# A change to a kernel

A Trainium2 kernel in raw Bass. Each change is traced through the code before it is run; then its result is given, and at the end why.

## The inputs

The reference program's inputs, by name, type and shape:

~~~text
x: float32 [4, 512, 128]
ctx_1024: float32 [4, 77, 128]
mask_BxSxS2_ff1: float32 [4, 512, 77]
mask_BxS2_bf0: bool [4, 77]
mask_BxS2_bf1: bool [4, 77]
g_xattn: float32 [4]
g_ffn: float32 [4]
L0_xattn_Wq: float32 [128, 128]
L0_xattn_bq: float32 [128]
L0_xattn_Wk: float32 [128, 128]
L0_xattn_bk: float32 [128]
L0_xattn_Wv: float32 [128, 128]
L0_xattn_bv: float32 [128]
L0_ffn_W_fc: float32 [512, 128]
L0_ffn_ln_w: float32 [512]
L0_ffn_ln_b: float32 [512]
L0_ffn_W_proj: float32 [128, 512]
L1_xattn_Wq: float32 [128, 128]
L1_xattn_bq: float32 [128]
L1_xattn_Wk: float32 [128, 128]
L1_xattn_bk: float32 [128]
L1_xattn_Wv: float32 [128, 128]
L1_xattn_bv: float32 [128]
L1_xattn_Wo: float32 [128, 128]
L1_xattn_bo: float32 [128]
L1_xattn_logit_scale: float32 [16]
L1_xattn_bias_table: float32 [257, 16]
L1_ffn_gate_w: float32 [128, 64]
L1_ffn_gate_b: float32 [64]
L1_ffn_w1: float32 [64, 128, 512]
L1_ffn_b1: float32 [64, 512]
L1_ffn_w2: float32 [64, 512, 128]
L1_ffn_b2: float32 [64, 128]
L2_xattn_ln_x_g: float32 [128]
L2_xattn_ln_x_b: float32 [128]
L2_xattn_ln_l_g: float32 [128]
L2_xattn_ln_l_b: float32 [128]
L2_xattn_qn_g: float32 [64]
L2_xattn_kn_g: float32 [64]
L2_xattn_Wq: float32 [128, 1024]
L2_xattn_Wkv: float32 [128, 2048]
L2_xattn_Wout: float32 [1024, 128]
L2_xattn_bout: float32 [128]
L2_ffn_router_w: float32 [128, 8]
L2_ffn_w1: float32 [8, 128, 352]
L2_ffn_v1: float32 [8, 128, 352]
L2_ffn_w2: float32 [8, 352, 128]
L2_ffn_bias: float32 [128]
L3_xattn_Wq: float32 [128, 128]
L3_xattn_Wk: float32 [128, 128]
L3_xattn_Wv: float32 [128, 128]
L3_xattn_Wo: float32 [128, 128]
L3_xattn_q_norm_w: float32 [8]
L3_xattn_k_norm_w: float32 [8]
L3_ffn_Wg: float32 [16, 128]
L3_ffn_We_gate: float32 [16, 64, 128]
L3_ffn_We_up: float32 [16, 64, 128]
L3_ffn_We_down: float32 [16, 128, 64]
L3_ffn_Ws_gate: float32 [256, 128]
L3_ffn_Ws_up: float32 [256, 128]
L3_ffn_Ws_down: float32 [128, 256]
L3_ffn_Wsg: float32 [1, 128]
~~~

## The kernel

This version passes the check below. Parts that the changes do not touch are left out, as marked.

~~~python
from contextlib import ExitStack, contextmanager
import concourse.bass as bass
import numpy as np
from concourse import mybir
F32 = mybir.dt.float32
BF16 = mybir.dt.bfloat16
I32 = mybir.dt.int32
U32 = mybir.dt.uint32
ALU = mybir.AluOpType
ACT = mybir.ActivationFunctionType
AX = mybir.AxisListType
B, S, D = 4, 512, 128
T = B * S
P = 128
# ... lines 15 to 17 left out
H, DH = 16, 8
QUAD, HQ = 4, 4
ROWS = HQ * SK
CH = 3
CR = -(-ROWS // CH)
NEG = -131072.0
LN_EPS = 1e-5
# ... lines 25 to 32 left out
    def sem(self, name):
        if self.phases:
            self.phases[-1].append(self.nc.alloc_semaphore(name))
            return self.phases[-1][-1]
        return self.ctx.enter_context(self.nc.semaphore(name))
# ... lines 38 to 47 left out
    c.xT = c.keep("xT", [P, T])
    c.xn = c.keep("xn", [P, T])
    c.center = c.keep("center", [P, P])
    c.mean = c.keep("mean", [P, P])
# ... lines 52 to 61 left out
    c.gates = c.keep("gates", [P, 8])
    loaded, got, x_in = c.sem("shared_loaded"), c.sem("shared_cast"), c.sem("x_loaded")
# ... lines 64 to 77 left out
        def _(act):
            act.wait_ge(loaded, 12 * 16)
            nc.scalar.activation(c.gates[:, :], c.gates[:, :], ACT.Tanh).then_inc(got, 1)
        @block.vector
        def _(dve):
            dve.wait_ge(loaded, 12 * 16)
            nc.vector.tensor_copy(c.identb[:, :], c.ident[:, :]).then_inc(got, 1)
            nc.vector.tensor_copy(c.sel[:, :], c.self[:, :]).then_inc(got, 1)
            nc.vector.memset(c.onesb[:, :], 1.0).then_inc(got, 1)
            nc.vector.tensor_reduce(c.quadmask[:, :], c.headmask[:, :].rearrange("p (g h) -> p h g", g=QUAD),
                                    AX.X, ALU.add).then_inc(got, 1)
            dve.wait_ge(got, 5)
def layer_norm(c, name, pieces, loads=None, scratch=None, eps=LN_EPS):
# ... lines 91 to 93 left out
    with ExitStack() as ctx, c.phase():
        cen = ctx.enter_context(nc.psum_tensor(name + "_cen", [P, 4, 512], F32))
        var = ctx.enter_context(nc.psum_tensor(name + "_var", [P, 4, 512], F32))
        if scratch is None:
            scratch = ctx.enter_context(nc.sbuf_tensor(name + "_scratch", [P, 6, 512], F32))
        sq, lnv, rstd = scratch[:, 0:2, :], scratch[:, 2:4, :], scratch[:, 4:6, :]
        centred, squared, var_ready, logged, rstd_ready, normed, shifted = (
            c.sem(f"{name}_{s}") for s in ("centred", "squared", "var_ready", "logged", "rstd_ready", "normed", "shifted"))
# ... lines 102 to 104 left out
                def _(sp):
                    loads(sp)
            @block.tensor
            def _(pe):
                def variance(i):
                    w = pieces[i][2]
                    pe.wait_ge(squared, i + 1)
                    nc.tensor.matmul(var[:, i % 4, :w], c.mean[:, :], sq[:, i % 2, :w],
                                     start=True, stop=True).then_inc(var_ready, 1)
# ... lines 114 to 162 left out
def norm_x(c, name, loads=None, scratch=None):
    layer_norm(c, name, [(c.xT[:, s:s + S], c.xn[:, s:s + S], S) for s in range(0, T, S)], loads, scratch)
# ... lines 165 to 169 left out
        self.loaded = c.sem("f0_loaded")
    def load(self, sp):
        for dst, src in ((self.fc, "F0_W1"), (self.proj, "F0_W2"), (self.ln, "F0_ln")):
# ... lines 173 to 182 left out
        def ps(n, shape):
            return ctx.enter_context(nc.psum_tensor(f"{name}_{n}", shape, F32))
        def sem(n):
            return c.sem(f"{name}_{n}")
# ... lines 187 to 190 left out
        sq, lnv, rstd = (sb(n, [P, 2, S]) for n in ("sq", "lnv", "rstd"))
        h, hs = sb("h", [P, RING, S]), sb("hs", [P, RING, S])
        hp, hq, hsum = sb("hp", [P, S]), sb("hq", [P, S]), sb("hsum", [P, 2, S])
        sp_, sq_, ssum = sb("sp", [P, S]), sb("sqq", [P, S]), sb("ssum", [P, 2, S])
# ... lines 195 to 199 left out
        (centred, squared, var_ready, logged, rstd_ready, normed) = (
            sem(n) for n in ("centred", "squared", "var_ready", "logged", "rstd_ready", "normed"))
# ... lines 202 to 314 left out
                def normal(b):
                    dve.wait_ge(rstd_ready, b + 1)
                    nc.vector.tensor_tensor(c.xn[:, tokens(b)], CY[:, b, :], rstd[:, b % 2, :],
                                            ALU.mult).then_inc(normed, 1)
                def variance(b):
                    dve.wait_ge(mu_sq, b + 1)
                    nc.vector.scalar_tensor_tensor(out=v[:, b, :], in0=MM[:, 1, :], scalar=1.0 / NJ, in1=mu2[:, :],
                                                   op0=ALU.mult, op1=ALU.subtract).then_inc(var_made, 1)
# ... lines 323 to 410 left out
class Router:
    def __init__(self, c, ctx, name, E, weight, bias=None):
        self.c, self.name, self.E, self.weight, self.bias = c, name, E, weight, bias
        self.w = ctx.enter_context(c.nc.sbuf_tensor(name + "_w", [P, E], F32))
        self.bb = ctx.enter_context(c.nc.sbuf_tensor(name + "_bb", [P, E], F32))
        self.loaded = c.sem(name + "_loaded")
# ... lines 417 to 421 left out
    nc, name, E, w, bb, loaded = c.nc, router.name, router.E, router.w, router.bb, router.loaded
# ... lines 423 to 432 left out
        nload = 32 if router.bias else 16
# ... lines 434 to 437 left out
            def _(pe):
                pe.wait_ge(loaded, nload)
                for t in range(TILES):
                    mm = nc.tensor.matmul(L[:, t * E:(t + 1) * E], c.xn[:, t * P:(t + 1) * P], w[:, :],
                                          start=True, stop=True)
                mm.then_inc(logits, 1)
            @block.scalar
            def _(act):
                if softmax:
                    nc.scalar.preload_act_table_set(LOG_EXP)
                    act.wait_ge(made, 2)
                    nc.scalar.activation(e[:, :, :], s[:, :, :], ACT.Exp).then_inc(exped, 1)
# ... lines 450 to 508 left out
def sorted_glu_moe(c, name, gate):
    nc, d = c.nc, c.dram
    E, F, FP, K, NJ = 8, 352, 384, 2, 3
    NT = T * K // P + E - 1
    NTP = 40
    FETCH, SEND, AHEAD = 8, 4, 6
    with ExitStack() as whole, c.phase():
        def sem(n):
            return c.sem(f"{name}_{n}")
# ... lines 518 to 526 left out
            bias = sb("bias", [P, 2])
            src, dest = sb("src", [P, NTP], U32), sb("dest", [P, NTP], U32)
# ... lines 529 to 572 left out
                    sem(n) for n in ("centred", "squared", "var_ready", "logged", "rstd_ready", "normed"))
# ... lines 574 to 592 left out
                        def variance(b):
                            pe.wait_ge(squared, b + 1)
                            if b >= 2:
                                pe.wait_ge(logged, b - 1)
                            nc.tensor.matmul(VAR[:, b % 2, :], c.mean[:, :], sq[:, b % 2, :], start=True,
                                             stop=True).then_inc(var_ready, 1)
# ... lines 599 to 643 left out
                        def square(b):
                            act.wait_ge(centred, b + 1)
                            if b >= 2:
                                act.wait_ge(var_ready, b - 1)
                            nc.scalar.activation(sq[:, b % 2, :], CEN[:, b, :], ACT.Square).then_inc(squared, 1)
# ... lines 649 to 684 left out
                        def normal(b):
                            dve.wait_ge(rstd_ready, b + 1)
                            nc.vector.tensor_tensor(c.xn[:, tokens(b)], CEN[:, b, :], rstd[:, b % 2, :],
                                                    ALU.mult).then_inc(normed, 1)
# ... lines 689 to 849 left out
                def _(sp):
                    gather(sp, 0)
# ... lines 852 to 1017 left out
        self.gate, self.up, self.down = (sb(n, [P, 10, P]) for n in ("Wg", "Wu", "Wd"))
        self.router, self.shared = sb("Wr", [P, 16]), sb("wsg", [P, P])
        self.pair = sb("pair", [48, 8, P])
        self.loaded = c.sem("f3_loaded")
    def load(self, sp):
        d = self.c.dram
        for dst, src in ((self.gate[:, :, :], "F3_Wg"), (self.up[:, :, :], "F3_Wu"), (self.down[:, :, :], "F3_Wd"),
                         (self.router[:, :], "F3_router"), (self.shared[:, :], "F3_Wsg")):
# ... lines 1026 to 1036 left out
        def ps(n, shape):
            return ctx.enter_context(nc.psum_tensor(f"{name}_{n}", shape, F32))
        def sem(n):
            return c.sem(f"{name}_{n}")
        Wg, Wu, Wd, wr, wsg, pair = (weights.gate, weights.up, weights.down, weights.router, weights.shared,
                                     weights.pair)
        sq, lnv, rstd = (sb(n, [P, 2, S]) for n in ("sq", "lnv", "rstd"))
# ... lines 1044 to 1046 left out
        dif, th, wk = sb("dif", [P, QT]), sb("th", [P, QT]), sb("wk", [P, 2, QT])
# ... lines 1048 to 1056 left out
        (centred, squared, var_ready, logged, rstd_ready, normed, pair_made) = (
            sem(n) for n in ("centred", "squared", "var_ready", "logged", "rstd_ready", "normed", "pair_made"))
# ... lines 1059 to 1070 left out
            def _(sp):
                for b in range(B):
                    sp.wait_ge(x_updated, b + 1)
                    sp.dma_start(out[:, tokens(b)], c.xT[:, tokens(b)]).then_inc(stored, 16)
                sp.wait_ge(stored, 16 * B)
            @block.tensor
            def _(pe):
                def variance(b):
                    pe.wait_ge(squared, b + 1)
                    if b >= 2:
                        pe.wait_ge(logged, b - 1)
                    nc.tensor.matmul(BP[:, b % 2, :], c.mean[:, :], sq[:, b % 2, :], start=True,
                                     stop=True).then_inc(var_ready, 1)
# ... lines 1084 to 1192 left out
                def normal(b):
                    dve.wait_ge(rstd_ready, b + 1)
                    nc.vector.tensor_tensor(c.xn[:, tokens(b)], GU[:, b, :], rstd[:, b % 2, :],
                                            ALU.mult).then_inc(normed, 1)
# ... lines 1197 to 1295 left out
class ExpertRing:
    EARLY, ROUTED, SLOTS = 8, 12, 16
    PAIRS = 32
    def __init__(self, c, ctx):
        self.slots = [self.buffers(c, ctx, i) for i in range(self.EARLY)]
        self.loaded = [c.sem(f"ring_loaded{i}") for i in range(self.SLOTS)]
# ... lines 1302 to 1309 left out
        for dst, src in zip(self.slots[slot], (self.w1_dram, self.w2_dram)):
# ... lines 1311 to 1324 left out
def capacity_moe(c, name, gate, ring):
    nc, d = c.nc, c.dram
    E, K, CAP = 64, 3, 64
    PAIRS = ring.PAIRS
    FETCH, SEND, AHEAD = 8, 4, 6
    with ExitStack() as whole, c.phase():
        def sem(n):
            return c.sem(f"{name}_{n}")
# ... lines 1333 to 1340 left out
            src, dest = sb("src", [P, PAIRS], U32), sb("dest", [P, PAIRS], U32)
# ... lines 1342 to 1373 left out
                    sem(n) for n in ("centred", "squared", "var_ready", "logged", "rstd_ready", "normed"))
# ... lines 1375 to 1396 left out
                        def variance(b):
                            pe.wait_ge(squared, b + 1)
                            if b >= 2:
                                pe.wait_ge(logged, b - 1)
                            nc.tensor.matmul(VAR[:, b % 2, :], c.mean[:, :], sq[:, b % 2, :], start=True,
                                             stop=True).then_inc(var_ready, 1)
# ... lines 1403 to 1463 left out
                        def square(b):
                            act.wait_ge(centred, b + 1)
                            if b >= 2:
                                act.wait_ge(var_ready, b - 1)
                            nc.scalar.activation(sq[:, b % 2, :], CEN[:, b, :], ACT.Square).then_inc(squared, 1)
# ... lines 1469 to 1505 left out
                        def normal(b):
                            dve.wait_ge(rstd_ready, b + 1)
                            nc.vector.tensor_tensor(c.xn[:, tokens(b)], CEN[:, b, :], rstd[:, b % 2, :],
                                                    ALU.mult).then_inc(normed, 1)
# ... lines 1510 to 1656 left out
                def _(sp):
                    for n in range(ring.ROUTED, ring.SLOTS):
                        ring.load(sp, n)
                    for n in range(ring.SLOTS, PAIRS):
                        sp.wait_ge(y_ready, n - ring.SLOTS + 1)
                        ring.load(sp, n)
                    for i in range(SEND):
                        sp.wait_ge(rows_out[i], 16 * (PAIRS // SEND))
                    gather(sp, 0)
# ... lines 1666 to 1804 left out
def latent_attention(c, name, gate):
    nc, d = c.nc, c.dram
    NP, HD, NK = 8, 64, 5
    R = B * NP
    with ExitStack() as ctx, c.phase():
        def sb(n, shape, dt=F32):
            return ctx.enter_context(nc.sbuf_tensor(f"{name}_{n}", shape, dt))
        def ps(n, shape):
            return ctx.enter_context(nc.psum_tensor(f"{name}_{n}", shape, F32))
        def sem(n):
            return c.sem(f"{name}_{n}")
        cn = sb("cn", [P, B * SK])
        Wq, Wk, Wv = (sb(n, [P, NP * P]) for n in ("Wq", "Wk", "Wv"))
        Wo = sb("Wo", [P, NP, P])
        vec = sb("vec", [P, 8])
        cv = sb("cv", [P, 2])
        blk = sb("blk", [P, P])
        ones64 = sb("ones64", [P, HD])
        keym = sb("keym", [P, B * SK], I32)
        negQ = sb("negQ", [P, B, SK], BF16)
        rowm = sb("rowm", [P, B], I32)
# ... lines 1826 to 1831 left out
        sq, clip, lnn, rn = (sb(n, [P, 2, S]) for n in ("sq", "clip", "lnn", "rn"))
# ... lines 1833 to 1836 left out
        prob = sb("prob", [P, 2 * NK, S])
        acc = sb("acc", [P, 2, S])
        lnd, rden = sb("lnd", [P, S]), sb("rden", [P, S])
        on = sb("on", [P, NP, S])
        loaded, vec_in, prep = sem("loaded"), sem("vec_in"), sem("prep")
        loads = [(Wq[:, :], "A2_Wq"), (Wk[:, :], "A2_Wk"), (Wv[:, :], "A2_Wv"), (Wo[:, :, :], "A2_Wo"),
                 (blk[:, :], "blk64"), (rowm[0:SK, :], "rowmask2")]
        nload = 16 * (len(loads) + 1)
        def start_loads(sp):
            sp.dma_start(vec[:, :], d["A2_vec"]).then_inc(vec_in, 16)
            for dst, src in loads:
                sp.dma_start(dst, d[src]).then_inc(loaded, 16)
            sp.dma_start(keym[:, :], d["keymask2"].partition_broadcast(P)).then_inc(loaded, 16)
# ... lines 1850 to 1854 left out
        TP, SP = ps("TP", [P, 2, S]), ps("SP", [P, 2, S])
        MS = ps("MS", [P, 2, S])
        DEN, O = MS[:, 0, :], MS[:, 1, :]
        QP, KP = (ps(n, [P, S]) for n in ("QP", "KP"))
# ... lines 1859 to 1892 left out
        with nc.Block() as block:
# ... lines 1894 to 2087 left out
                def rms(g):
                    act.wait_ge(ms_clipped, g + 1)
                    nc.scalar.activation(lnn[:, :, :], clip[:, :, :], ACT.Ln).then_inc(ms_log, 1)
                    act.wait_ge(ms_log, g + 1)
                    if g:
                        act.wait_ge(q_normed, g)
                        act.wait_ge(k_normed, g)
                    nc.scalar.activation(rn[:, :, :], lnn[:, :, :], ACT.Exp, scale=-0.5).then_inc(ms_rms, 1)
# ... lines 2096 to 2157 left out
            def _(dve):
# ... lines 2159 to 2192 left out
                def reduce(g, u):
# ... lines 2194 to 2318 left out
def quad_attention(c, name, gate, wq, wk, wv, bq=None, bk=None, bv=None, wo=None, bo=None,
                   mask=False, relbias=False, rope=False, more_loads=None):
    nc, d = c.nc, c.dram
    with ExitStack() as ctx, c.phase():
        def sb(n, shape, dt=F32):
            return ctx.enter_context(nc.sbuf_tensor(f"{name}_{n}", shape, dt))
        def ps(n, shape):
            return ctx.enter_context(nc.psum_tensor(f"{name}_{n}", shape, F32))
        def sem(n):
            return c.sem(f"{name}_{n}")
        adds = mask or relbias
        Wq, Wk, Wv = sb("Wq", [P, P]), sb("Wk", [P, P]), sb("Wv", [P, P])
        vec = sb("vec", [P, 8])
        cv = sb("cv", [P, 6])
        kT = sb("kT", [P, B * SK])
# ... lines 2334 to 2336 left out
        qT = sb("qT", [P, T])
        qb = sb("qb", [P, T], BF16)
        nm = sb("nm", [P, QT, P], BF16)
        negm = sb("negm", [P, 2, S], BF16)
        prob = sb("prob", [P, 8, 512])
        lnd, rden, osb, on, up = (sb(n, [P, S]) for n in ("lnd", "rden", "osb", "on", "up"))
# ... lines 2343 to 2346 left out
        if mask:
            maskT = sb("maskT", [P, B * CH, S])
            maskQ = sb("maskQ", [P, B * QT, SK])
            maskQb = sb("maskQb", [P, B * QT, SK], BF16)
        if relbias:
            biasT = sb("biasT", [P, QUAD * CH, S])
            biasQ = sb("biasQ", [P, 3, QUAD * ROWS])
            biasQb = sb("biasQb", [P, 3, QUAD * ROWS], BF16)
            keym = sb("keym", [P, B * SK], I32)
            negQ = sb("negQ", [P, B, SK], BF16)
            keep = sb("keep", [P, B * SK])
            rowm = sb("rowm", [P, B * CH], I32)
            rowkeep = sb("rowkeep", [P, B, 2 * CH])
        if rope:
            Wqp, Wkp = sb("Wqp", [P, P]), sb("Wkp", [P, P])
            blk8 = sb("blk8", [P, P])
# ... lines 2363 to 2394 stand in the diff
            "q_added", "q_made", "q_cast", "v_ready", "v_made", "consts", "exp_scale", "kb_made", "masked", "k_step",
            "k_spread", "tall_made"))
        (s_ready, s_used, nm_turned, negm_ready, t_ready, t_added, p_ready, pv_done, den_log, den_ready, o_copied,
         o_normed, y_ready, up_ready, x_updated) = (sem(n) for n in (
            "s_ready", "s_used", "nm_turned", "negm_ready", "t_ready", "t_added", "p_ready", "pv_done", "den_log",
            "den_ready", "o_copied", "o_normed", "y_ready", "up_ready", "x_updated"))
        NU = 2 * QT
        N = B * CH
        UNITS = ((0, 1, 2), (3, 4, 5), (6, 7))
        KV = B * SK
# ... lines 2405 to 2428 stand in the diff
                                             start=True, stop=False)
                        if relbias:
                            nc.tensor.matmul(out, c.identb[:, :], biasQb[:, min(t, 2), g * ROWS:(g + 1) * ROWS],
# ... lines 2432 to 2438 stand in the diff
                                             start=False, stop=False)
                        mm = nc.tensor.matmul(out, qb[quarter(g), b * S + t * P:b * S + (t + 1) * P],
                                              kexpb[quarter(g), b, :], start=not adds, stop=True)
                    mm.then_inc(s_ready, 1)
                def turn(b):
                    pe.wait_ge(s_used, (b + 1) * NU)
# ... lines 2445 to 2460 left out
                def values(n):
# ... lines 2462 to 2470 left out
                    for g in range(QUAD):
                        mm = nc.tensor.matmul(DEN[quarter(g), :], c.rowmask[0:r, i, :],
                                              prob[0:r, 4 * (n % 2) + g, :], start=i == 0, stop=i == CH - 1)
                    mm.then_inc(pv_done, 1)
                def output(b):
# ... lines 2476 to 2507 stand in the diff
                                              start=True, stop=True)
# ... lines 2509 to 2541 stand in the diff
                    scores(n)
                    if wo and i == 1 and b:
# ... lines 2544 to 2556 left out
            def _(act):
# ... lines 2558 to 2569 left out
                def denominators(b):
# ... lines 2571 to 2575 left out
                    nc.scalar.activation(rden[:, :], lnd[:, :], ACT.Exp, scale=-1.0).then_inc(den_ready, 1)
                    if b < B - 1:
                        nc.scalar.copy(osb[:, :], O[:, :]).then_inc(o_copied, 1)
                def raise_by(b):
                    act.wait_ge(y_ready if wo else o_normed, b + 1)
                    if b:
# ... lines 2582 to 2626 stand in the diff
                for n in range(N):
                    b, i = divmod(n, CH)
                    exponential(n, 0)
# ... lines 2630 to 2637 left out
            def _(dve):
                def reduce(b, u):
                    t, half = u // 2, u % 2
                    dve.wait_ge(s_ready, b * NU + u + 1)
                    if b and u == 0:
# ... lines 2643 to 2649 stand in the diff
                    nc.vector.tensor_copy(negm[:, b % 2, :], turned).then_inc(negm_ready, 1)
                def add(n, j):
                    if not adds:
# ... lines 2653 to 2655 left out
                    dve.wait_ge(t_ready, QUAD * n + g + 2)
# ... lines 2657 to 2662 left out
                    else:
                        nc.vector.scalar_tensor_tensor(
                            out=added[0:r, g:g + 2, :],
# ... lines 2666 to 2672 stand in the diff
                    nc.vector.tensor_scalar(cv[:, 0:1], cv[:, 3:4], 4.0, DH ** -0.5, ALU.min,
                                            ALU.mult).then_inc(consts, 1)
                else:
# ... lines 2676 to 2690 stand in the diff
                                            None, ALU.mult).then_inc(masked, 1)
                    nc.vector.tensor_scalar(rowkeep[0:CR, :, 0:CH], rows, -1.0, 1.0, ALU.mult,
                                            ALU.add).then_inc(masked, 1)
                    nc.vector.tensor_scalar(rowkeep[0:CR, :, CH:], rows, NEG, None, ALU.mult).then_inc(masked, 1)
                    nc.vector.tensor_scalar(keep[:, :], keym[:, :], -1.0, 1.0, ALU.mult, ALU.add).then_inc(k_step, 1)
                    dve.wait_ge(k_step, 1)
                    dve.wait_ge(k_made, 1)
                    nc.vector.tensor_tensor(kT[:, :], kT[:, :], keep[:, :], ALU.mult).then_inc(k_step, 1)
                    dve.wait_ge(k_step, 2)
# ... lines 2700 to 2715 stand in the diff
                nc.vector.tensor_tensor(
                    kexp[:, :, :].rearrange("p b (h k) -> p b h k", h=HQ),
                    kT[:, :].rearrange("p (b a k) -> p b a k", b=B, a=1).broadcast_to([P, B, HQ, SK]),
                    c.quadmask[:, :].rearrange("p (b h k) -> p b h k", b=1, k=1).broadcast_to([P, B, HQ, SK]),
                    ALU.mult).then_inc(k_spread, 1)
# ... lines 2721 to 2731 stand in the diff
                    dve.wait_ge(q_added, b + 1)
                    dve.wait_ge(q_rms, b + 1)
                    nc.vector.tensor_tensor(qT[:, b * S:(b + 1) * S], ra[:, i, :], rr[:, i, :],
                                            ALU.mult).then_inc(q_made, 1)
                def cast(b):
                    dve.wait_ge(q_made, b + 1)
                    nc.vector.tensor_copy(qb[:, b * S:(b + 1) * S], qT[:, b * S:(b + 1) * S]).then_inc(q_cast, 1)
                def spread_values(b):
                    dve.wait_ge(v_ready, b + 1)
                    for i, j in ((0, 2), (2, 3)):
                        r, n = rows_of(i), j - i
                        nc.vector.tensor_tensor(
                            vexp[0:r, b, i * P:j * P].rearrange("p (i g e) -> p i g e", i=n, g=QUAD),
# ... lines 2745 to 2765 stand in the diff
                for n in range(N):
                    b, i = divmod(n, CH)
                    units = UNITS[i] if b + 1 < B else ()
                    if mask and i == 0:
# ... lines 2770 to 2780 left out
                nc.vector.tensor_tensor(on[:, :], O[:, :], rden[:, :], ALU.mult).then_inc(o_normed, 1)
                dve.wait_ge(up_ready, B)
                nc.vector.tensor_tensor(c.xT[:, T - S:], c.xT[:, T - S:], up[:, :], ALU.add).then_inc(x_updated, 1)
                dve.wait_ge(x_updated, B)
# ... lines 2785 to 2793 stand in the diff
                        pool.wait_ge(tall_made, b)
                        rows = maskT[0:CR, b * CH:(b + 1) * CH, :]
                        nc.gpsimd.tensor_scalar(rows, rows, 1e4, -1e4, ALU.mult, ALU.add).then_inc(tall_made, 1)
                for b in range(B - 1):
# ... lines 2798 to 2801 left out
                    tokens = c.xT[:, b * S:(b + 1) * S]
                    nc.gpsimd.tensor_tensor(tokens, tokens, up[:, :], ALU.add).then_inc(x_updated, 1)
def flamingo_kernel(nc, dram, out):
    with ExitStack() as ctx:
        c = Core(nc, ctx, dram)
        load_shared(c)
        with ExitStack() as until_moe:
            ring = ExpertRing(c, until_moe)
            ternary = TernaryWeights(c, until_moe)
            quad_attention(c, "a0", 0, "L0_Wq", "L0_Wk", "L0_Wv", bq=True, bk=True, bv=True, mask=True,
                           more_loads=first_loads(c, ring, ternary))
            ternary_ffn(c, "f0", 4, ternary)
            quad_attention(c, "a1", 1, "L1_Wq", "L1_Wk", "L1_Wv", bq=True, bk=True, bv=True, wo="L1_Wo", bo=True,
                           relbias=True)
# ... lines 2816 to 2821 left out
def shape_constants():
# ... lines 2823 to 2836 left out
    def rope(n, theta):
        freqs = f(theta) ** (-np.arange(0, DH, 2, dtype=f) / f(DH))
        ang = np.arange(n, dtype=f)[:, None] * freqs[None]
        half = d % DH % (DH // 2)
# ... lines 2841 to 2844 left out
    k["kcs"] = np.stack([np.tile(kc[:, ::-1], (1, B)), np.tile(ks[:, ::-1], (1, B))], 1)
# ... lines 2846 to 2852 left out
def layout(i):
# ... lines 2854 to 2858 left out
    o["gates"] = np.tile(np.concatenate([a["g_xattn"], a["g_ffn"]])[None], (P, 1))
# ... lines 2860 to 2866 left out
    half = DH // 2
# ... lines 2868 to 2881 left out
    mt[:, :ROWS] = np.tile(m.transpose(0, 2, 1), (1, HQ, 1))
# ... lines 2883 to 2891 left out
    rk[:, :ROWS] = np.tile(km, (1, HQ))
# ... lines 2893 to 2895 left out
    bias = a["L1_xattn_bias_table"][rel].transpose(2, 1, 0)
# ... lines 2897 to 2948 left out
~~~

## The check

Each version is built for the chip and then run in the instruction-level simulator with its race detector on. The run must end, and the outputs must be finite and agree with the reference within bounds. A version can fail by a data race, a semaphore race, a deadlock, NaN or inf, wrong values, a read of memory that it has not written, or a refusal by the build. The simulator fills memory that was never written with NaN and refuses most reads of bytes that still belong to an earlier tile.

## Change 1, to the kernel above

~~~diff
--- before.py
+++ after.py
@@ -2363,32 +2363,39 @@
             qcs = sb("qcs", [P, 2, S])
             kcs = sb("kcs", [P, 2, B * SK])
             rsq, rln, rr, ra, rb = (sb(n, [P, 2, S]) for n in ("rsq", "rln", "rr", "ra", "rb"))
-        loaded, tall_in, bq_loaded, bq_cast = sem("loaded"), sem("tall_in"), sem("bq_loaded"), sem("bq_cast")
-        loads = [(Wq[:, :], d[wq]), (Wk[:, :], d[wk]), (Wv[:, :], d[wv]), (vec[:, :], d[name + "_vec"])]
+        k_in, loaded, tall_in, bq_cast = sem("k_in"), sem("loaded"), sem("tall_in"), sem("bq_cast")
+        bq_loaded = [sem(f"bq_loaded{i}") for i in range(3)]
+        first = [(Wk[:, :], d[wk]), (vec[:, :], d[name + "_vec"])]
+        loads = [(Wq[:, :], d[wq]), (Wv[:, :], d[wv])]
         if wo:
             loads.append((Wo[:, :], d[wo]))
         if mask:
             loads.append((maskQ[:, :, :], d["maskQ"]))
         if relbias:
-            loads += [(keym[:, :], d["keymask"].partition_broadcast(P)), (rowm[0:CR, :], d["rowkeymask"])]
+            first += [(keym[:, :], d["keymask"].partition_broadcast(P)), (rowm[0:CR, :], d["rowkeymask"])]
         if rope:
-            loads += [(Wqp[:, :], d[wq + "_p"]), (Wkp[:, :], d[wk + "_p"]), (blk8[:, :], d["blk8"]),
-                      (qcs[:, :, :], d["qcs"]), (kcs[:, :, :], d["kcs"])]
-        nload = 16 * len(loads)
+            first += [(Wkp[:, :], d[wk + "_p"]), (blk8[:, :], d["blk8"]), (kcs[:, :, :], d["kcs"])]
+            loads += [(Wqp[:, :], d[wq + "_p"]), (qcs[:, :, :], d["qcs"])]
+        nfirst, nload = 16 * len(first), 16 * len(loads)
         EVEN = CR - CR % 16
         def start_loads(sp):
-            if relbias:
-                sp.dma_start(biasQ[:, :, :], d["biasQ"]).then_inc(bq_loaded, 16)
+            for dst, src in first:
+                sp.dma_start(dst, src).then_inc(k_in, 16)
             for dst, src in loads:
                 sp.dma_start(dst, src).then_inc(loaded, 16)
+            if relbias:
+                for i in range(3):
+                    sp.dma_start(biasQ[:, i, :], d["biasQ"][:, i, :]).then_inc(bq_loaded[i], 16)
             if adds:
                 dst, src = (maskT, d["maskT"]) if mask else (biasT, d["biasT"])
                 sp.dma_start(dst[0:EVEN, :, :], src[0:EVEN, :, :]).then_inc(tall_in, 16)
                 sp.dma_start(dst[EVEN:CR, :, :], src[EVEN:CR, :, :]).then_inc(tall_in, 16)
-        norm_x(c, name + "_n", start_loads, prob)
-        TP, A = ps("TP", [P, QUAD, 512]), ps("A", [P, 2, 512])
-        O, DEN = ps("O", [P, 512]), ps("DEN", [P, 512])
+        TP, A, OD = ps("TP", [P, QUAD, 512]), ps("A", [P, 2, 512]), ps("OD", [P, 2, 512])
+        O, DEN = OD[:, 0, :], OD[:, 1, :]
         turned = A[:, 0, 0:S // 2].bitcast(BF16)
+        sq, lnv, rstd = prob[:, 0:2, :], prob[:, 2:4, :], prob[:, 4:6, :]
+        (centred, squared, var_ready, logged, rstd_ready, normed) = (
+            sem(n) for n in ("centred", "squared", "var_ready", "logged", "rstd_ready", "normed"))
         (k_ready, k_sq, k_ms, k_log, k_made, q_ready, q_sq, q_ms, q_log, q_rms, q_parts, q_added, q_made, q_cast,
          v_ready, v_made, consts, exp_scale, kb_made, masked, k_step, k_spread, tall_made) = (sem(n) for n in (
             "k_ready", "k_sq", "k_ms", "k_log", "k_made", "q_ready", "q_sq", "q_ms", "q_log", "q_rms", "q_parts",
@@ -2405,24 +2412,36 @@
         def quarter(g):
             return slice(32 * g, 32 * g + 32)
         with nc.Block() as block:
-            if more_loads:
-                @block.sync
-                def _(sp):
+            @block.sync
+            def _(sp):
+                start_loads(sp)
+                if more_loads:
                     more_loads(sp)
             @block.tensor
             def _(pe):
                 def maxima(b, u):
                     t, half = u // 2, u % 2
+                    bank = OD if b == 0 and half else A
                     if u == 0:
                         pe.wait_ge(q_cast, b + 1)
                         pe.wait_ge(kb_made, 1)
-                    if b * NU + u:
+                    if b == 0 and u == 0 and rope:
+                        pe.wait_ge(q_parts, 8)
+                    if b == 0 and u == 1:
+                        pe.wait_ge(logged, B)
+                        if rope:
+                            pe.wait_ge(q_log, B)
+                    if b == 0 and half == 0 and relbias and t < 3:
+                        pe.wait_ge(bq_cast, t + 1)
+                    if b == 0 and u >= 2:
+                        pe.wait_ge(s_used, u - 1)
+                    if b:
                         pe.wait_ge(s_used, b * NU + u)
                     if u == 0 and b:
                         pe.wait_ge(negm_ready, b)
                     for j in range(2):
                         g = 2 * half + j
-                        out = A[:, j, 0:ROWS]
+                        out = bank[:, j, 0:ROWS]
                         if mask:
                             nc.tensor.matmul(out.rearrange("p (h k) -> p h k", h=HQ), c.identb[:, :],
                                              maskQb[:, b * QT + t:b * QT + t + 1, :].broadcast_to([P, HQ, SK]),
@@ -2432,7 +2451,7 @@
                                              start=True, stop=False)
                     for j in range(2):
                         g = 2 * half + j
-                        out = A[:, j, 0:ROWS]
+                        out = bank[:, j, 0:ROWS]
                         if relbias:
                             nc.tensor.matmul(out.rearrange("p (h k) -> p h k", h=HQ), c.onesb[quarter(g), :],
                                              negQ[quarter(g), b:b + 1, :].broadcast_to([32, HQ, SK]),
@@ -2476,32 +2495,40 @@
                     pe.wait_ge(den_log, b + 1)
                     pe.wait_ge(o_normed, b + 1)
                     nc.tensor.matmul(DEN[:, :], Wo[:, :], on[:, :], start=True, stop=True).then_inc(y_ready, 1)
-                pe.wait_ge(loaded, nload)
                 ctxall = c.ctxrep[:, :, 0:SK]
-                nc.tensor.matmul(DEN[:, 0:KV], Wk[:, :], ctxall, start=True, stop=True).then_inc(k_ready, 1)
-                if rope:
-                    nc.tensor.matmul(O[:, 0:KV], Wkp[:, :], ctxall, start=True, stop=True).then_inc(k_ready, 1)
+                def centre(b):
+                    nc.tensor.matmul(TP[:, b, :], c.center[:, :], c.xT[:, b * S:(b + 1) * S], start=True,
+                                     stop=True).then_inc(centred, 1)
+                def variance(b):
+                    pe.wait_ge(squared, b + 1)
+                    if b >= 2:
+                        pe.wait_ge(logged, b - 1)
+                    nc.tensor.matmul(OD[:, b % 2, :], c.mean[:, :], sq[:, b % 2, :], start=True,
+                                     stop=True).then_inc(var_ready, 1)
                 def queries(b):
                     tokens = c.xn[:, b * S:(b + 1) * S]
-                    if not rope:
-                        if b >= 2:
-                            pe.wait_ge(q_made, b - 1)
-                        nc.tensor.matmul(A[:, b % 2, :], Wq[:, :], tokens, start=True, stop=True).then_inc(q_ready, 1)
-                        return
-                    if b >= 2:
-                        pe.wait_ge(q_parts, 2 * (b - 1))
-                    pair = TP if b % 2 else A
-                    nc.tensor.matmul(pair[:, 0, :], Wq[:, :], tokens, start=True, stop=True).then_inc(q_ready, 1)
-                    nc.tensor.matmul(pair[:, 1, :], Wqp[:, :], tokens, start=True, stop=True).then_inc(q_ready, 1)
+                    pe.wait_ge(normed, b + 1)
+                    nc.tensor.matmul(TP[:, b, :], Wq[:, :], tokens, start=True, stop=True).then_inc(q_ready, 1)
+                    if rope:
+                        if b < 2:
+                            pe.wait_ge(k_made, 2)
+                        else:
+                            pe.wait_ge(q_parts, 2 * (b - 1))
+                        nc.tensor.matmul(A[:, b % 2, :], Wqp[:, :], tokens, start=True, stop=True).then_inc(q_ready, 1)
                 def squares(b):
                     pe.wait_ge(q_sq, b + 1)
-                    if b == 0:
-                        pe.wait_ge(k_made, 2)
-                    if b >= 2:
+                    if b < 2:
+                        pe.wait_ge(logged, b + 3)
+                    else:
                         pe.wait_ge(q_log, b - 1)
-                    nc.tensor.matmul((DEN, O)[b % 2][:, :], blk8[:, :], rsq[:, b % 2, :], start=True,
+                    nc.tensor.matmul(OD[:, b % 2, :], blk8[:, :], rsq[:, b % 2, :], start=True,
                                      stop=True).then_inc(q_ms, 1)
                 def own_values(b):
+                    if rope:
+                        pe.wait_ge(q_parts, 2 * b + 1)
+                        pe.wait_ge(q_sq, b + 1)
+                    else:
+                        pe.wait_ge(q_cast, b + 1)
                     for i in range(CH):
                         mm = nc.tensor.matmul(TP[0:rows_of(i), b, i * P:(i + 1) * P],
                                               c.ctxrep[:, b, i * CR:i * CR + rows_of(i)], Wv[:, :],
@@ -2509,33 +2536,46 @@
                     if wo and bv and b == B - 1:
                         mm = nc.tensor.matmul(TP[:, b, 511:512], Wo[:, :], vec[:, 2:3], start=True, stop=True)
                     mm.then_inc(v_ready, 1)
+                for b in range(B - 1):
+                    centre(b)
+                pe.wait_ge(k_in, nfirst)
+                nc.tensor.matmul(A[:, 0, 0:KV], Wk[:, :], ctxall, start=True, stop=True).then_inc(k_ready, 1)
                 if rope:
-                    queries(0)
+                    nc.tensor.matmul(A[:, 1, 0:KV], Wkp[:, :], ctxall, start=True, stop=True).then_inc(k_ready, 1)
                     pe.wait_ge(k_sq, 1)
-                    nc.tensor.matmul(TP[:, 3, 0:KV], blk8[:, :], prob[:, 0, 0:KV], start=True, stop=True).then_inc(k_ms, 1)
-                    queries(1)
+                    nc.tensor.matmul(TP[:, 3, 0:KV], blk8[:, :], lnd[:, 0:KV], start=True, stop=True).then_inc(k_ms, 1)
+                    variance(0)
+                    pe.wait_ge(k_log, 1)
+                    centre(3)
+                else:
+                    centre(3)
+                    variance(0)
+                variance(1)
+                pe.wait_ge(loaded, nload)
+                queries(0)
+                variance(2)
+                queries(1)
+                variance(3)
+                if rope:
+                    queries(2)
                     squares(0)
+                    queries(3)
+                    for b in range(1, B):
+                        squares(b)
+                    for b in range(B):
+                        own_values(b)
+                else:
                     queries(2)
-                    squares(1)
+                    own_values(0)
                     queries(3)
-                    squares(2)
-                    squares(3)
-                    pe.wait_ge(q_parts, 8)
-                else:
-                    for b in range(B):
-                        queries(b)
-                for b in range(B):
-                    own_values(b)
-                pe.wait_ge(q_made, B)
-                if relbias:
-                    pe.wait_ge(bq_cast, 2)
                 if adds:
                     pe.wait_ge(masked, 1)
                 for u in range(NU):
                     maxima(0, u)
+                    if not rope and u in (2, 4, 6):
+                        own_values(u // 2)
                 turn(0)
                 pe.wait_ge(v_made, 2 * B)
-                pe.wait_ge(k_made, 2 if rope else 1)
                 for n in range(N):
                     b, i = divmod(n, CH)
                     units = UNITS[i] if b + 1 < B else ()
@@ -2582,45 +2622,78 @@
                         act.wait_ge(x_updated, b)
                     nc.scalar.activation(up[:, :], DEN[:, :] if wo else on[:, :], ACT.Identity, bias=cv[:, 2:3],
                                          scale=c.gates[:, gate:gate + 1]).then_inc(up_ready, 1)
+                def square_x(b):
+                    act.wait_ge(centred, b + 1)
+                    if b >= 2:
+                        act.wait_ge(var_ready, b - 1)
+                    nc.scalar.activation(sq[:, b % 2, :], TP[:, b, :], ACT.Square).then_inc(squared, 1)
+                def scale_x(b):
+                    act.wait_ge(var_ready, b + 1)
+                    if b >= 2:
+                        act.wait_ge(normed, b - 1)
+                    nc.scalar.activation(lnv[:, b % 2, :], OD[:, b % 2, :], ACT.Ln, bias=LN_EPS).then_inc(logged, 1)
+                    act.wait_ge(logged, b + 1)
+                    nc.scalar.activation(rstd[:, b % 2, :], lnv[:, b % 2, :], ACT.Exp, scale=-0.5)\
+                        .then_inc(rstd_ready, 1)
                 nc.scalar.preload_act_table_set(LOG_EXP)
-                act.wait_ge(loaded, nload)
+                square_x(0)
+                act.wait_ge(k_in, nfirst)
                 if relbias:
                     nc.scalar.activation(cv[:, 3:4], vec[:, 4:5], ACT.Exp).then_inc(exp_scale, 1)
+                act.wait_ge(k_ready, 1)
                 if rope:
                     def square(b):
                         act.wait_ge(q_ready, 2 * b + 1)
                         if b >= 2:
                             act.wait_ge(q_ms, b - 1)
-                        nc.scalar.activation(rsq[:, b % 2, :], (TP if b % 2 else A)[:, 0, :],
-                                             ACT.Square).then_inc(q_sq, 1)
+                        nc.scalar.activation(rsq[:, b % 2, :], TP[:, b, :], ACT.Square).then_inc(q_sq, 1)
                     def rms(b):
                         act.wait_ge(q_ms, b + 1)
-                        nc.scalar.activation(rln[:, b % 2, :], (DEN, O)[b % 2][:, :], ACT.Ln,
+                        nc.scalar.activation(rln[:, b % 2, :], OD[:, b % 2, :], ACT.Ln,
                                              bias=DH * 1e-6).then_inc(q_log, 1)
                         act.wait_ge(q_log, b + 1)
                         if b >= 2:
                             act.wait_ge(q_made, b - 1)
                         nc.scalar.activation(rr[:, b % 2, :], rln[:, b % 2, :], ACT.Exp, scale=-0.5).then_inc(q_rms, 1)
-                    act.wait_ge(k_ready, 1)
-                    nc.scalar.activation(prob[:, 0, 0:KV], DEN[:, 0:KV], ACT.Square).then_inc(k_sq, 1)
+                    nc.scalar.activation(lnd[:, 0:KV], A[:, 0, 0:KV], ACT.Square).then_inc(k_sq, 1)
+                    square_x(1)
+                    act.wait_ge(k_ms, 1)
+                    nc.scalar.activation(rden[:, 0:KV], TP[:, 3, 0:KV], ACT.Ln, bias=1e-6,
+                                         scale=1.0 / DH).then_inc(k_log, 1)
+                    scale_x(0)
+                    act.wait_ge(k_log, 1)
+                    nc.scalar.activation(osb[:, 0:KV], rden[:, 0:KV], ACT.Exp, scale=-0.5).then_inc(k_log, 1)
+                    square_x(2)
+                    scale_x(1)
+                    square_x(3)
+                    scale_x(2)
                     square(0)
-                    act.wait_ge(k_ms, 1)
-                    nc.scalar.activation(prob[:, 1, 0:KV], TP[:, 3, 0:KV], ACT.Ln, bias=1e-6,
-                                         scale=1.0 / DH).then_inc(k_log, 1)
-                    act.wait_ge(k_log, 1)
-                    nc.scalar.activation(prob[:, 2, 0:KV], prob[:, 1, 0:KV], ACT.Exp, scale=-0.5).then_inc(k_log, 1)
-                    for b in range(1, B):
+                    scale_x(3)
+                    square(1)
+                    for b in range(2, B):
+                        rms(b - 2)
                         square(b)
-                        rms(b - 1)
+                    rms(B - 2)
                     rms(B - 1)
                 else:
-                    act.wait_ge(k_ready, 1)
-                    nc.scalar.activation(kT[:, :], DEN[:, 0:KV], ACT.Identity, bias=vec[:, 1:2]).then_inc(k_made, 1)
+                    nc.scalar.activation(kT[:, :], A[:, 0, 0:KV], ACT.Identity, bias=vec[:, 1:2]).then_inc(k_made, 1)
+                    def own_queries(b):
+                        act.wait_ge(q_ready, b + 1)
+                        nc.scalar.activation(qT[:, b * S:(b + 1) * S], TP[:, b, :], ACT.Identity, bias=cv[:, 1:2],
+                                             scale=cv[:, 0:1]).then_inc(q_made, 1)
+                        nc.scalar.activation(qb[:, b * S:(b + 1) * S], TP[:, b, :], ACT.Identity, bias=cv[:, 1:2],
+                                             scale=cv[:, 0:1]).then_inc(q_cast, 1)
+                    square_x(1)
+                    scale_x(0)
+                    square_x(2)
+                    scale_x(1)
+                    square_x(3)
                     act.wait_ge(consts, 3)
-                    for b in range(B):
-                        act.wait_ge(q_ready, b + 1)
-                        nc.scalar.activation(qT[:, b * S:(b + 1) * S], A[:, b % 2, :], ACT.Identity, bias=cv[:, 1:2],
-                                             scale=cv[:, 0:1]).then_inc(q_made, 1)
+                    own_queries(0)
+                    scale_x(2)
+                    scale_x(3)
+                    for b in range(1, B):
+                        own_queries(b)
                 act.wait_ge(consts, 5 if wo and bv else 4)
                 if relbias:
                     act.wait_ge(masked, 3)
@@ -2643,7 +2716,7 @@
                         dve.wait_ge(nm_turned, b)
                     nc.vector.tensor_reduce(
                         nm[:, t, 64 * half:64 * half + 64].rearrange("p (a x) -> p a x", a=2)[:, :, 0:HQ],
-                        A[:, :, 0:ROWS].rearrange("p a (h k) -> p a h k", h=HQ),
+                        (OD if b == 0 and half else A)[:, :, 0:ROWS].rearrange("p a (h k) -> p a h k", h=HQ),
                         AX.X, ALU.max, negate=True).then_inc(s_used, 1)
                 def shift(b):
                     dve.wait_ge(nm_turned, b + 1)
@@ -2666,7 +2739,11 @@
                             in0=biasT[0:r, :, :].rearrange("p (g i) s -> p g i s", g=QUAD)[:, g:g + 2, i, :],
                             scalar=rowkeep[0:r, b, i:i + 1], in1=TP[0:r, g:g + 2, :], op0=ALU.mult,
                             op1=ALU.add).then_inc(t_added, 1)
-                dve.wait_ge(loaded, nload)
+                def normal(b):
+                    dve.wait_ge(rstd_ready, b + 1)
+                    nc.vector.tensor_tensor(c.xn[:, b * S:(b + 1) * S], TP[:, b, :], rstd[:, b % 2, :],
+                                            ALU.mult).then_inc(normed, 1)
+                dve.wait_ge(k_in, nfirst)
                 nc.vector.memset(nm[:, :, :], 0.0).then_inc(consts, 1)
                 if relbias:
                     dve.wait_ge(exp_scale, 1)
@@ -2676,15 +2753,6 @@
                     nc.vector.memset(cv[:, 0:1], DH ** -0.5).then_inc(consts, 1)
                 dve.wait_ge(consts, 2)
                 nc.vector.tensor_tensor(cv[:, 1:2], vec[:, 0:1], cv[:, 0:1], ALU.mult).then_inc(consts, 1)
-                if wo and bv:
-                    dve.wait_ge(v_ready, B)
-                    nc.vector.tensor_tensor(cv[:, 4:5], TP[:, B - 1, 511:512], vec[:, 3:4], ALU.add).then_inc(consts, 1)
-                    dve.wait_ge(consts, 4)
-                nc.vector.tensor_tensor(cv[:, 2:3], cv[:, 4:5] if wo and bv else vec[:, 3:4] if wo else vec[:, 2:3],
-                                        c.gates[:, gate:gate + 1], ALU.mult).then_inc(consts, 1)
-                if mask:
-                    nc.vector.tensor_scalar(maskQb[:, :, :], maskQ[:, :, :], 1e4, -1e4, ALU.mult,
-                                            ALU.add).then_inc(masked, 1)
                 if relbias:
                     rows = rowm[0:CR, :].rearrange("p (b i) -> p b i", b=B)
                     nc.vector.tensor_scalar(negQ[:, :, :], keym[:, :].rearrange("p (b k) -> p b k", b=B), NEG / 32,
@@ -2700,16 +2768,16 @@
                 elif rope:
                     dve.wait_ge(k_ready, 2)
                     dve.wait_ge(k_sq, 1)
-                    nc.vector.scalar_tensor_tensor(out=prob[:, 3, 0:KV], in0=DEN[:, 0:KV], scalar=vec[:, 4:5],
+                    nc.vector.scalar_tensor_tensor(out=on[:, 0:KV], in0=A[:, 0, 0:KV], scalar=vec[:, 4:5],
                                                    in1=kcs[:, 0, :], op0=ALU.mult, op1=ALU.mult).then_inc(k_made, 1)
-                    nc.vector.scalar_tensor_tensor(out=prob[:, 4, 0:KV], in0=O[:, 0:KV], scalar=vec[:, 5:6],
+                    nc.vector.scalar_tensor_tensor(out=up[:, 0:KV], in0=A[:, 1, 0:KV], scalar=vec[:, 5:6],
                                                    in1=kcs[:, 1, :], op0=ALU.mult, op1=ALU.mult).then_inc(k_made, 1)
                     dve.wait_ge(k_made, 2)
-                    nc.vector.tensor_tensor(prob[:, 5, 0:KV], prob[:, 3, 0:KV], prob[:, 4, 0:KV],
+                    nc.vector.tensor_tensor(prob[:, 6, 0:KV], on[:, 0:KV], up[:, 0:KV],
                                             ALU.add).then_inc(k_step, 1)
                     dve.wait_ge(k_step, 1)
                     dve.wait_ge(k_log, 2)
-                    nc.vector.tensor_tensor(kT[:, :], prob[:, 5, 0:KV], prob[:, 2, 0:KV], ALU.mult).then_inc(k_step, 1)
+                    nc.vector.tensor_tensor(kT[:, :], prob[:, 6, 0:KV], osb[:, 0:KV], ALU.mult).then_inc(k_step, 1)
                     dve.wait_ge(k_step, 2)
                 else:
                     dve.wait_ge(k_made, 1)
@@ -2721,11 +2789,11 @@
                 dve.wait_ge(k_spread, 1)
                 nc.vector.tensor_copy(kexpb[:, :, :], kexp[:, :, :]).then_inc(kb_made, 1)
                 def rotate(b):
-                    pair, i = TP if b % 2 else A, b % 2
+                    i = b % 2
                     dve.wait_ge(q_ready, 2 * b + 2)
-                    nc.vector.scalar_tensor_tensor(out=ra[:, i, :], in0=pair[:, 0, :], scalar=vec[:, 6:7],
+                    nc.vector.scalar_tensor_tensor(out=ra[:, i, :], in0=TP[:, b, :], scalar=vec[:, 6:7],
                                                    in1=qcs[:, 0, :], op0=ALU.mult, op1=ALU.mult).then_inc(q_parts, 1)
-                    nc.vector.scalar_tensor_tensor(out=rb[:, i, :], in0=pair[:, 1, :], scalar=vec[:, 7:8],
+                    nc.vector.scalar_tensor_tensor(out=rb[:, i, :], in0=A[:, i, :], scalar=vec[:, 7:8],
                                                    in1=qcs[:, 1, :], op0=ALU.mult, op1=ALU.mult).then_inc(q_parts, 1)
                     dve.wait_ge(q_parts, 2 * b + 2)
                     nc.vector.tensor_tensor(ra[:, i, :], ra[:, i, :], rb[:, i, :], ALU.add).then_inc(q_added, 1)
@@ -2745,21 +2813,36 @@
                             TP[0:r, b, i * P:j * P].rearrange("p (i g e) -> p i g e", i=n, g=QUAD),
                             c.rowmask[0:r, i:j, :].rearrange("p i (g e) -> p i g e", g=1)
                             .broadcast_to([r, n, QUAD, 32]), ALU.mult).then_inc(v_made, 1)
-                for b in range(B):
-                    if rope:
+                normal(0)
+                normal(1)
+                if mask:
+                    dve.wait_ge(loaded, nload)
+                    nc.vector.tensor_scalar(maskQb[:, :, :], maskQ[:, :, :], 1e4, -1e4, ALU.mult,
+                                            ALU.add).then_inc(masked, 1)
+                normal(2)
+                normal(3)
+                if rope:
+                    dve.wait_ge(loaded, nload)
+                    for b in range(B):
                         rotate(b)
-                    cast(b)
+                        cast(b)
+                reduce(0, 0)
+                reduce(0, 1)
                 if mask:
                     dve.wait_ge(tall_in, 32)
                     nc.vector.tensor_scalar(maskT[0:CR, 0:CH, :], maskT[0:CR, 0:CH, :], 1e4, -1e4, ALU.mult,
                                             ALU.add).then_inc(tall_made, 1)
-                reduce(0, 0)
-                reduce(0, 1)
                 for b in range(B):
                     spread_values(b)
                     if b < 3:
                         reduce(0, 2 * b + 2)
                         reduce(0, 2 * b + 3)
+                if wo and bv:
+                    dve.wait_ge(v_ready, B)
+                    nc.vector.tensor_tensor(cv[:, 4:5], TP[:, B - 1, 511:512], vec[:, 3:4], ALU.add).then_inc(consts, 1)
+                    dve.wait_ge(consts, 4)
+                nc.vector.tensor_tensor(cv[:, 2:3], cv[:, 4:5] if wo and bv else vec[:, 3:4] if wo else vec[:, 2:3],
+                                        c.gates[:, gate:gate + 1], ALU.mult).then_inc(consts, 1)
                 shift(0)
                 if relbias:
                     dve.wait_ge(tall_in, 32)
@@ -2785,9 +2868,9 @@
             @block.gpsimd
             def _(pool):
                 if relbias:
-                    pool.wait_ge(bq_loaded, 16)
-                    nc.gpsimd.tensor_copy(biasQb[:, 0:1, :], biasQ[:, 0:1, :]).then_inc(bq_cast, 1)
-                    nc.gpsimd.tensor_copy(biasQb[:, 1:3, :], biasQ[:, 1:3, :]).then_inc(bq_cast, 1)
+                    for i in range(3):
+                        pool.wait_ge(bq_loaded[i], 16)
+                        nc.gpsimd.tensor_copy(biasQb[:, i:i + 1, :], biasQ[:, i:i + 1, :]).then_inc(bq_cast, 1)
                 if mask:
                     pool.wait_ge(tall_in, 32)
                     for b in range(1, B):
~~~

### Trace

1. Hunks in order.
 - Setup: `loads` splits into `first` (semaphore `k_in`) and `loads` (`loaded`); biasQ arrives in three DMAs on `bq_loaded[0..2]`; `norm_x` goes; PSUM becomes TP (4 banks), A (2), OD (2), with O and DEN as slices of OD; sq/lnv/rstd are slices 0-5 of `prob`.
 - Sync block: `start_loads` now runs inside the block.
 - PE `maxima`: OD for odd halves of b=0, new waits.
 - PE prologue: `centre`, `variance`, `queries`, `squares`, `own_values`, new order.
 - ACT: `square_x`, `scale_x`, `own_queries`, K scratch in lnd/rden/osb.
 - DVE: `reduce` bank, `normal`, K scratch in on/up/prob[6], reordered constants, casts only under rope.
 - Pool: three casts.

2. PSUM size. TP 4 + A 2 + OD 2 = 8 banks of 2 KiB, the same total as TP 4 + A 2 + O 1 + DEN 1. `layer_norm`'s own 8 banks are gone. SBUF gains nothing. This closes.

3. Non-rope PE order: centre(0..2) into TP 0-2, K into A0, centre(3), variance(0), variance(1), queries(0), variance(2), queries(1), variance(3), queries(2), own_values(0), queries(3), maxima. ACT order: square_x(0), K, square_x(1), scale_x(0), square_x(2), scale_x(1), square_x(3), own_queries(0), scale_x(2), scale_x(3), own_queries(1..3). DVE: K expansion, normal(0..3), reduces. Does a cycle exist?
 square_x(2) waits var_ready 1, from variance(0). scale_x(1) needs variance(1), which needs squared 2. square_x(3) needs var_ready 2. own_queries(0) needs q_ready 1, from queries(0), which needs normed 1 and loaded. normed 1 needs rstd_ready 1, from scale_x(0). variance(2) needs squared 3 and logged 1. scale_x(2) needs var_ready 3 and normed 1. queries(1) needs normed 2, scale_x(1). variance(3) needs squared 4, logged 2. scale_x(3) needs normed 2. queries(2) needs normed 3. own_values(0) needs q_cast 1. queries(3) needs normed 4. No cycle. DVE's K path needs k_made 1 from ACT, issued before square_x(1); `consts` 3 comes before it on DVE. In the mask case DVE waits `loaded` between normal(1) and normal(2), a DMA count only. This closes.

4. Bank reuse without rope. queries(b) overwrites TP[b], which square_x(b) and normal(b) read. normed b+1 covers normal(b), and normal(b) follows rstd_ready b+1, which follows squared b+1. own_values(b) overwrites TP[b] after q_cast b+1. The qT read on TP[b] is earlier on ACT in order, and the qb activation increments q_cast after it; ScalarE completes in FIFO order. K's A0: maxima(0,0) waits kb_made 1, which follows k_made. Closed.

5. PE `maxima` without rope. At u=0 (A) q_cast 1, kb_made 1. q_cast must cover later tokens, since scores use qb[b*S+t*P], all in b=0. Good. At u=1 (OD): logged 4 covers the variance reads. u=2 waits s_used 1, u=3 waits s_used 2. At b=1, u=0 waits s_used 8 and q_cast 2. DVE reduces units in order and, for b=0, alternates banks A and OD. After reduce(0,7), turn(0) waits s_used 8 and writes `turned` in A0. O and DEN are first written by values after this. own_values(1) sits after maxima(0,2) and waits q_cast 2; own_queries(1) waits q_ready 2, already issued. own_values(3) at u=6 waits q_cast 4, from q_ready 4, which PE issued. DVE: reduce(0,0), reduce(0,1), spread_values(0) waits v_ready 1, reduce(0,2), reduce(0,3), spread_values(1) waits v_ready 2, issued after maxima(0,2). maxima(0,3) waits s_used 2. maxima(0,4) waits s_used 3, own_values(2), maxima(0,5) waits s_used 4, maxima(0,6) waits s_used 5, own_values(3). DVE reduce(0,4) precedes spread_values(2). No cycle.

6. Does own_values(3) with `wo and bv` read ready data? Wo is in `loads`, waited at `loaded, nload`; vec is in k_in, waited. It writes TP[:,3,511], while own_values needs i*P up to 384 columns. DVE reads it after v_ready 4. The cv[:,4:5] read is covered by `consts` 4, and ACT's wait of 5 matches: memset, cv0, cv1, cv4, cv2. Without wo: 4. The branch before the first raise precedes nothing of DVE's that depends on later ACT work: ACT waits consts 5 before the exponential loop, and DVE reaches it after spread_values(3) and reduces, which need q_cast 4, issued earlier. `masked` 3 on ACT is made earlier. Closed.

7. `masked` with mask: PE waits 1 before maxima; it comes from maskQb after `loaded`. With relbias the first increment is negQ; vec/keym are in k_in. bq_cast t+1 gates biasQb slice t, with min(t,2)=2 for t=3, covered by the earlier wait. Pool FIFO casts share no cross-core data. The increments of bq_cast come from one queue in order. rowm and keym sit in `first`. Closed.

8. Does `sq`/`lnv`/`rstd` in prob get overwritten early? exponential(0,...) writes prob 0-3 on ACT after p waits on t_ready, which PE issues after turn(0). The last readers: variance(3) reads sq on PE, before t_ready; normal(3) reads rstd on DVE before reduce(0,0), whose s_used gates turn(0). lnv is ACT's own. prob[:,6] under rope is read by DVE before kb_made. Closed by ordering.

9. Rope PE: centre(0..2), K in A0, K' in A1, wait k_sq, K variance to TP3, variance(0), wait k_log 1, centre(3). k_ready counts 2, while ACT waits `k_ready, 1`; it reads only A0 while PE writes A1, separate banks. lnd is written by ACT, read by PE after k_sq. DVE waits k_ready 2 and k_sq 1 before reading A0, so ACT and DVE do not collide there. k_log 1 ends ACT's TP3 read before centre(3). ACT: square_x(1) before k_ms; scale_x(0) needs variance(0), which needs squared 1. Good. K scratch on/up/osb: first later uses are far after.
 queries(0) waits k_made 2, freeing A0/A1; queries(1) the same. queries(2) waits q_parts 2, queries(3) waits q_parts 4. squares(0) waits q_sq 1 and logged 3; squares(1) logged 4. PE order: queries(1), variance(3), queries(2), squares(0), queries(3). queries(2) needs normed 3 and q_parts 2 from rotate(0). DVE does normal(0..3) before rotate(0). normal(3) needs rstd_ready 4: scale_x(3) after square(0), needing q_ready 1 only. variance(3) precedes queries(2). Good. ACT then square(1): q_ready 3. rms(0): q_ms 1 from squares(0), after queries(2). square(2): q_ready 5, q_ms 1. rms(1): squares(1), after queries(3), which waits q_parts 4 from rotate(1).

10. What does rotate(0) require? `dve.wait_ge(q_ready, 2 * b + 2)`: q_ready counts Wq then Wqp in pairs; 2 for b=0. It then waits q_rms 1, from rms(0), which follows square(1) on ACT and squares(0) on PE. squares(0) follows queries(2), which needs q_parts 2, already produced inside rotate(0). No cycle. queries(3) needs q_parts 4 from rotate(1), after q_rms 1; rms(0) precedes. rotate(1) needs q_ready 4. squares(1) needs q_sq 2. Good.

11. Is there a TP[b] collision under rope between square(b) on ACT and rotate(b) on DVE? Square reads TP[b] after q_ready 2b+1. rotate reads TP[b] after q_ready 2b+2. Nothing orders them: rotate waits only on q_ready, then q_parts, q_added, and q_rms after its PSUM reads. The old code had the same pair on `pair[:, 0, :]`, with no q_sq wait in the printed rotate. The Trainium skill's PSUM page says ScalarE and VectorE reads of one bank × quadrant at once raise an error. For b=0, DVE is delayed past normal(3), which needs scale_x(3), issued on ACT after square(0); this orders b=0. For b=1, square(1) follows scale_x(3) on ACT; rotate(1) waits q_rms 1 through rotate(0) on DVE, and rms(0) follows square(1) on ACT. For b=2, rotate(2) follows q_rms 2 from rms(1); the ACT order is square(1), rms(0), square(2), rms(1), square(3), rms(2), rms(3). rms(1) follows square(2), so b=2 is ordered. For b=3, rotate(3) follows q_rms 3 from rms(2), after square(3). All closed by FIFO order.

12. Similarly square_x(b) against normal(b): ordered in step 4. Other pair: K read of A0 without rope, ACT only. Reads of TP[0] by own_queries twice are one engine. spread_values(b) reads TP[b] after v_ready. own_values under rope waits q_parts 2b+1 and q_sq b+1, covering both readers.

13. Rope `maxima`: u=0 waits q_parts 8, so A is free; u=1 waits logged 4 and q_log 4, so OD's rms reads finished. For rope, own_values(0..3) precede. q_made and q_cast come from DVE in order; qT reads by `scores` need q_made. Without rope `pe.wait_ge(q_made, B)` was removed, yet qT of batch b on ACT precedes q_cast b+1 in FIFO, which maxima(b,0) waits on. For scores(n), kexp reads follow kb_made. PE no longer waits k_made at the end; kb_made covers it, since kexp is made before it on DVE.

14. Cross-phase hazards: xT is read by centre(b) without a wait at block start; the previous Block ends and DMA of x for the first phase must have landed. For a0, x comes through `x_in`, sem "x_loaded", in load_shared; whether that block waits for it stands in left-out lines 64-77. The removed norm_x call passes only `start_loads` as loads, so layer_norm received no x wait visible either, and its centring lines are left out. `c.center` is in the `loaded` set that load_shared waits on. SP's `more_loads` follows start_loads on one queue with its own semaphores.

15. DMA destinations: prob is no DMA target. start_loads' writes hit Wq and others while nothing reads them. `d["biasQ"][:, i, :]` writes `biasQ[:, i, :]`, matching shapes [P, 4*ROWS]. ACT waits `k_in` before reading vec. DVE's cv[:,1:2] and ACT's `consts` 3 wait hold. In rope the qcs read is after `loaded`. In the wo case PE's wait on `loaded` covers Wo, and raise_by's bias is cv. The ACT bias LN_EPS matches the epsilon default of layer_norm.

16. Forecast: no cycle and no unordered pair appears in the printed lines. The riskiest new access is maxima(0,1) writing OD over the variance banks, closed by `pe.wait_ge(logged, B)` and, for rope, `pe.wait_ge(q_log, B)`. The residual doubt is whether x for a0 is awaited in unprinted lines. A pass is expected.

Verdict before the run: it passes the check (chance of passing: 73 in 100).

### Result

The version failed with a data race.

~~~text
PsumBankConflict: PSUM bank conflict (core 0): PE WRITE(a1_TP) and the earlier DVE READ(a1_TP) both use PSUM bank 3, partitions 0-31, and nothing orders them: the earlier instruction is DVE instruction #182 and engine PE is only synchronized with DVE instructions through #181.
Prior Instruction I-2153 : DVE TensorTensor wait:S[a1_v_ready]>=4 out=[dt.float32@a1_cv_set+4:[[6, 128], [1, 1]]] in=[dt.float32@a1_TP_set+2047:[[2048, 128], [1, 1]], dt.float32@a1_vec_set+3:[[8, 128], [1, 1]]] op=AluOpType.add  update:S[a1_consts]++1
Current Instruction I-1520 :  PE Matmult out=[dt.float32@a1_TP_set+1536:[[2048, 103], [1, 512]]] in=[dt.float32@a1_qT_set+196608:[[2048, 32], [1, 512]], dt.float32@a1_kexp_set+118272:[[1232, 32], [1, 103]]] start_tensor_calc=True stop_tensor_calc=False tile_size=(32, 128) tile_position=(96, 0) 
~~~

## Trying a fix

The message says that in phase a1 a PE matmul of qT with kexp writes `TP` bank 3 while nothing orders it after DVE instruction #182. That instruction reads `TP[:, B - 1, 511:512]` for `cv[:, 4:5]`; PE is synchronized only through #181. PE enters the score loop on `pe.wait_ge(v_made, 2 * B)`. In the old order DVE read column 511 before `spread_values`, so that count covered the read too. The change moved the `if wo and bv` block behind the loop, so the eighth `v_made` increment comes before the read. The read gives only `consts` 4, which PE never awaits. A repair can put that increment before the first score matmul. Moving the read ahead of `spread_values(3)` would also do, but a PE wait keeps the late placement. No other printed DVE read of `TP` moved behind its count.

~~~diff
--- before.py
+++ after.py
@@ -2577,4 +2577,6 @@
                 turn(0)
                 pe.wait_ge(v_made, 2 * B)
+                if wo and bv:
+                    pe.wait_ge(consts, 4)
                 for n in range(N):
                     b, i = divmod(n, CH)
~~~

With `wo and bv`, `consts` 4 is exactly the increment of the `TP` read, and the fifth comes only after DVE itself waits for 4. No cycle arises: DVE needs `v_ready` 4 and the first batch's maxima, all issued by PE before the new wait, and `shift(0)` comes later. No memory is added. The remaining risk is a second fault in a1's main loop or in a later rope phase that this stop hid. Chance of passing: 84 in 100.

The patched version passed the check.

The pass confirms that the missing order was between the column-511 add and PE's score writes; the patched version was not run on a chip. It cures the fault: `consts` 4 is incremented by the read itself, and the late placement of the add stays. The score matmuls for g = 0 to 2, outside bank 3, now also wait for the add. No printed line shows another place to mend.

## Why change 1 failed

The rule, given by the message and by the PSUM page of the Trainium skill, is that PE may not write a bank × quadrant that DVE is still reading unless something orders the two.

Before the change, the add stood ahead of `spread_values` on DVE. VectorE is strict FIFO, so PE's wait for the last `v_made` covered it.

A chip is exposed too. Overlap raises `PSUM_COLLISION` and mostly returns wrong data to the reader; a PE write that wins replaces the value bound for `cv[:, 4:5]`.

The trace in hindsight. Step 6 went wrong. It says "DVE reads it after v_ready 4" and closes. That checks only that the value is written before it is read, and never asks what holds back the next writer of bank 3. The same step counts `consts` 5, but that wait is on ACT and does not order PE.

Step 12 repeats the gap by taking `spread_values(b)` as the reader of TP[b] after `v_ready`, without the second reader in column 511 of bank 3. Step 16's claim that no unordered pair appears is therefore false.

The printed code was enough to raise the question, though the body of `scores` is left out, so any waits inside it cannot be read and the message settles the point. Bank 3 holds the scores of g = 3, as DVE's `in1=TP[0:r, g:g + 2, :]` in `add` and the message's tile position (96, 0) show. The removed `pe.wait_ge(k_made, 2 if rope else 1)` would not have covered the add either.

To carry over. When a change moves a PSUM access later on its engine, find the next access to that bank × quadrant by another engine and check that a semaphore it waits on, directly or through other waits, is incremented by the moved access or by something ordered after it. An access placed behind the last counted increment is not covered by that wait.
